# First-image load path reworked: raw token rows land in their ring chunks, new staging tiles, double-buffered DVE rows, pipelined ScalarE reorder and copy-in

A Trainium2 kernel in raw Bass, reviewed for correctness before it was run.

## The reference

~~~python
import numpy as np
import jax
import jax.numpy as jnp
def _softmax(x, axis=-1):
    return jax.nn.softmax(x, axis=axis)
def _gelu(x):
    return jax.nn.gelu(x, approximate=True)
def _silu(x):
    return jax.nn.silu(x)
def _sigmoid(x):
    return jax.nn.sigmoid(x)
def _layernorm(x, axis=-1, eps=1e-5):
    m = jnp.mean(x, axis=axis, keepdims=True)
    v = jnp.var(x, axis=axis, keepdims=True)
    return (x - m) / jnp.sqrt(v + eps)
def _scatter_add(tgt, idx, src, axis=0):
    return tgt.at[idx].add(src)
def _segment_sum(src, seg, n):
    return jax.ops.segment_sum(src, seg, n)
kernel_name = 'mk_conv_preact_d2_conv_nhwc512_5986df'
def setup_inputs(seed: int = 0):
    np.random.seed(seed)
    _w = jnp.asarray
    def _rec_inputs():
        import jax
        import jax.numpy as jnp
        _gk = jax.random.key(seed)
        x = -0.000125 + 0.9999 * jax.random.normal(jax.random.fold_in(_gk, 1), (8, 64, 128, 512), jnp.float32)
        return x
    x = _rec_inputs()
    def _L0_conv_setup():
        import jax, jax.numpy as jnp
        import numpy as np
        B, T1, T2, D, O = (8, 64, 128, 512, 512)
        key = jax.random.key(seed)
        k1, k2, k3 = jax.random.split(key, 3)
        X = jax.random.normal(k1, (B, T1, T2, D), dtype=jnp.float32)
        W = jax.random.normal(k2, (D, O), dtype=jnp.float32) * (1.0 / np.sqrt(D))
        b = jax.random.normal(k3, (O,), dtype=jnp.float32) * 0.01
        return {'X': X, 'W': W, 'b': b}
    _L0_conv_all = _L0_conv_setup()
    _L0_conv_in = {k: v for k, v in _L0_conv_all.items() if k in ('W', 'b', )}
    del _L0_conv_all
    def _L1_conv_setup():
        import jax, jax.numpy as jnp
        import numpy as np
        B, T1, T2, D, O = (8, 64, 128, 512, 512)
        key = jax.random.key(seed)
        k1, k2, k3 = jax.random.split(key, 3)
        X = jax.random.normal(k1, (B, T1, T2, D), dtype=jnp.float32)
        W = jax.random.normal(k2, (D, O), dtype=jnp.float32) * (1.0 / np.sqrt(D))
        b = jax.random.normal(k3, (O,), dtype=jnp.float32) * 0.01
        return {'X': X, 'W': W, 'b': b}
    _L1_conv_all = _L1_conv_setup()
    _L1_conv_in = {k: v for k, v in _L1_conv_all.items() if k in ('W', 'b', )}
    del _L1_conv_all
    return {
        "x": x,
        "L0_conv_W": _L0_conv_in["W"],
        "L0_conv_b": _L0_conv_in["b"],
        "L1_conv_W": _L1_conv_in["W"],
        "L1_conv_b": _L1_conv_in["b"],
    }
def reference(x, L0_conv_W, L0_conv_b, L1_conv_W, L1_conv_b):
    import jax
    import jax.numpy as jnp
    def _L0_conv_ref(X, W, b):
        import jax, jax.numpy as jnp
        import numpy as np
        B, T1, T2, D, O = (8, 64, 128, 512, 512)
        return jnp.tanh(jnp.einsum('btsd,do->btso', X, W) + b)
    def _L1_conv_ref(X, W, b):
        import jax, jax.numpy as jnp
        import numpy as np
        B, T1, T2, D, O = (8, 64, 128, 512, 512)
        return jnp.tanh(jnp.einsum('btsd,do->btso', X, W) + b)
    def _gn(v, G=32, eps=1e-5):
        B_, H_, W_, C_ = v.shape
        g = v.reshape(B_, H_, W_, G, C_ // G)
        m = jnp.mean(g, axis=(1, 2, 4), keepdims=True)
        s = jnp.var(g, axis=(1, 2, 4), keepdims=True)
        return ((g - m) / jnp.sqrt(s + eps)).reshape(v.shape)
    def _ln_c(v, eps=1e-6):
        m = jnp.mean(v, axis=-1, keepdims=True)
        s = jnp.var(v, axis=-1, keepdims=True)
        return (v - m) / jnp.sqrt(s + eps)
    def _ln_t(v, eps=1e-5):
        m = jnp.mean(v, axis=-1, keepdims=True)
        s = jnp.var(v, axis=-1, keepdims=True)
        return (v - m) / jnp.sqrt(s + eps)
    def _to_tokens(v):
        B_, H_, W_, C_ = v.shape
        return v.reshape(B_, H_ * W_, C_)
    def _from_tokens(t, like):
        return t.reshape(like.shape)
    x = x + _L0_conv_ref(_gn(x), L0_conv_W, L0_conv_b)
    x = x + _L1_conv_ref(_gn(x), L1_conv_W, L1_conv_b)
    return x
_drawn_inputs = setup_inputs
def setup_inputs(seed=0):
    import zlib
    import numpy as np
    out = dict(_drawn_inputs(seed))
    spreads = {}
    factors = {'L0_conv_b': 8.0, 'L1_conv_b': 8.0}
    for name, (base, spread) in spreads.items():
        noise = np.random.default_rng([zlib.crc32(name.encode()), seed]).standard_normal(out[name].shape)
        drawn = base * np.exp(spread * noise) if base else spread * noise
        out[name] = jnp.asarray(drawn.astype(out[name].dtype))
    for name, factor in factors.items():
        out[name] = (out[name] * factor).astype(out[name].dtype)
    return out
~~~

## The kernel before

This version passed the check below.

~~~python
from contextlib import ExitStack
import concourse.bass as bass
from concourse import mybir
F32 = mybir.dt.float32
F32R = mybir.dt.float32r
ALU = mybir.AluOpType
ACT = mybir.ActivationFunctionType
P = 128
IMAGES, HEIGHT, WIDTH, CHANNELS = 8, 64, 128, 512
GROUPS = 32
PER_GROUP = CHANNELS // GROUPS
EPS = 1e-5
LAYERS = 2
TOKENS = HEIGHT * WIDTH
KT = CHANNELS // P
CHUNK = 512
CHUNKS = TOKENS // CHUNK
UNITS = LAYERS * CHUNKS
LAST = CHUNKS - 1
STEPS = KT * KT
Q = 32
QUADS = P // Q
BLOCKS = CHUNK // Q
AT_EARLY = 4
AT_L1 = (8, 13, 17, 22)
AT_IN = (8, 13, 17, 22)
THREES = CHUNKS // 3
FIRST_TURNED = KT * (THREES + 1)
BN = 6
EARLY = CHUNKS - 2
BASE = 1
def preact_conv_stack(nc, x, w0, b0, w1, b1, out):
    def quads(a):
        return a.rearrange("n h w c -> n (h w) c").rearrange("n (j b i) (q d) -> n j q i b d", b=BLOCKS, i=Q, q=QUADS)
    x_quads, out_quads = quads(x), quads(out)
    x_tokens = x[0].rearrange("h w c -> (h w) c").rearrange("(j g p) c -> j p g c", g=KT, p=P)
    with ExitStack() as ctx:
        def sb(name, shape, dt=F32):
            return ctx.enter_context(nc.sbuf_tensor(name, shape, dt))
        def psum(name, shape):
            return ctx.enter_context(nc.psum_tensor(name, shape, F32))
        def sem(name):
            return ctx.enter_context(nc.semaphore(name))
        ring = sb("ring", [P, CHUNKS, KT, CHUNK])
        w_hi = sb("w_hi", [P, LAYERS, KT, CHANNELS], F32R)
        w_lo = sb("w_lo", [P, LAYERS, KT, CHANNELS], F32R)
        x_hi = sb("x_hi", [P, KT, CHUNK], F32R)
        x_lo = sb("x_lo", [P, KT, CHUNK], F32R)
        xn = sb("xn", [P, 2, CHUNK])
        th = sb("th", [P, KT, CHUNK])
        rows_in = sb("rows_in", [P, 2, BLOCKS, KT, Q])
        rows_out = sb("rows_out", [P, 2, BLOCKS, KT, Q])
        bias = sb("bias", [P, LAYERS, KT])
        group_mean = sb("group_mean", [P, P])
        stats = sb("stats", [P, KT, (CHUNKS + 1) * BN])
        early_agg = sb("early_agg", [P, KT, 2])
        minus_early = sb("minus_early", [P, KT])
        agg = sb("agg", [P, KT, 2])
        channel_var = sb("channel_var", [P, KT])
        moments = sb("moments", [P, KT, 2])
        minus_drift = sb("minus_drift", [P, KT])
        minus_mean = sb("minus_mean", [P, KT])
        var_eps = sb("var_eps", [P, KT])
        power = sb("power", [P, 1])
        rstd = sb("rstd", [P, KT])
        shift = sb("shift", [P, KT])
        scratch = rows_out[:, 0].rearrange("p b k i -> p (b k i)").rearrange("p (k c) -> p k c", k=KT)
        token_rows = [a.rearrange("p b k i -> p (b k i)").rearrange("p (g c) -> p g c", g=KT)
                      for a in (rows_in[:, 1], rows_out[:, 1])]
        tile_rows = [ring[:, LAST - 2], ring[:, LAST - 1]]
        identity = xn[:, 0, 0:P]
        w_raw = [th[:, :, :], scratch]
        acc = [[psum(f"acc{h}{o}", [P, CHUNK]) for o in range(KT)] for h in range(2)]
        early_sums = acc[0][KT - 1]
        moment_sums = acc[1][0]
        filled = sem("filled")
        identity_ready = sem("identity_ready")
        consts = sem("consts")
        w_come = [sem(f"w_come{l}") for l in range(LAYERS)]
        bias_come = sem("bias_come")
        w_high = sem("w_high")
        w_split = sem("w_split")
        rows_come = [sem(f"rows_come{i}") for i in range(2)]
        stored = [sem(f"stored{i}") for i in range(2)]
        first_come = [sem(f"first_come{i}") for i in range(3)]
        reordered = sem("reordered")
        transposed = sem("transposed")
        copied_in = sem("copied_in")
        turned_in = sem("turned_in")
        staged = sem("staged")
        turned_out = sem("turned_out")
        xn_ready = sem("xn_ready")
        hi_ready = sem("hi_ready")
        lo_ready = sem("lo_ready")
        steps_done = sem("steps_done")
        tanh_done = sem("tanh_done")
        added = sem("added")
        agg_ready = sem("agg_ready")
        parts_ready = sem("parts_ready")
        moments_ready = sem("moments_ready")
        moments_done = sem("moments_done")
        drift_kept = sem("drift_kept")
        var_ready = sem("var_ready")
        mean_ready = sem("mean_ready")
        early_ready = sem("early_ready")
        early_done = sem("early_done")
        early_kept = sem("early_kept")
        rstd_ready = sem("rstd_ready")
        shift_ready = sem("shift_ready")
        def used(u, k, by_output):
            return STEPS * u + ((KT - 1) * KT + k + 1 if by_output else KT * (k + 1))
        def summed(u, o, by_output):
            return STEPS * u + (KT * (o + 1) if by_output else (KT - 1) * KT + o + 1)
        def tanhs(u, o):
            return KT * (u + 1) + o + 1
        def loads(n, c):
            return CHUNKS // 2 * (n - 1) + c // 2 + 1 + (n if c % 2 == 0 else 0)
        def turns(n, c, k):
            return FIRST_TURNED + KT * (CHUNKS * (n - 1) + c) + k + 1
        def copies(m, k):
            return KT * (m + 2) + k + 1
        def w_parts(l, q):
            raw = w_raw[l].rearrange("p k (q o i) -> p q k o i", q=QUADS, i=Q)[:, q]
            hi, lo = (w[:, l].rearrange("p k (o q i) -> p q k o i", q=QUADS, i=Q)[:, q] for w in (w_hi, w_lo))
            return raw, hi, lo
        block = ctx.enter_context(nc.Block())
        @block.sync
        def _(sp):
            def load_half(n, c, half):
                for q in range(QUADS):
                    sp.dma_start(rows_in[Q * q:Q * q + Q, half].rearrange("i b k d -> i b (k d)"),
                                 x_quads[n, c, q]).then_inc(rows_come[half], 16)
            def load(n, c, half):
                sp.wait_ge(turned_in, turns(n, c - 2, KT - 1))
                load_half(n, c, half)
            def load_for_dve(j, first=False):
                if not first:
                    sp.wait_ge(turned_in, KT * j)
                for q in range(QUADS):
                    sp.dma_start(rows_in[Q * q:Q * q + Q, 0].rearrange("i b k d -> i b (k d)"),
                                 x_quads[0, 3 * j, q]).then_inc(first_come[2], 16)
            def load_for_pe(j, i, first=False):
                if not first:
                    sp.wait_ge(reordered, KT * (2 * j + i - 1))
                sp.dma_start(token_rows[i], x_tokens[3 * j + 1 + i]).then_inc(first_come[i], 16)
            def load_three(j, first=False):
                load_for_dve(j, first)
                load_for_pe(j, 0, first)
                load_for_pe(j, 1, first)
            def load_w(l, w, b):
                w_quads = w.rearrange("(q k i) o -> q i k o", q=QUADS, i=Q)
                b_quads = b.rearrange("(q k i) -> q i k", q=QUADS, i=Q)
                for q in range(QUADS):
                    sp.dma_start(w_raw[l][Q * q:Q * q + Q], w_quads[q]).then_inc(w_come[l], 16)
                    with nc.allow_non_contiguous_dma(reason="one bias value per partition"):
                        sp.dma_start(bias[Q * q:Q * q + Q, l, :], b_quads[q]).then_inc(bias_come, 16)
            def store(n, c, half):
                sp.wait_ge(turned_out, BASE + KT * (CHUNKS * n + c + 1))
                for q in range(QUADS):
                    sp.dma_start(out_quads[n, c, q], rows_out[Q * q:Q * q + Q, half]
                                 .rearrange("i b k d -> i b (k d)")).then_inc(stored[half], 16)
            def load_last_early(n, first=False):
                sp.wait_ge(turned_in, FIRST_TURNED if first else turns(n - 1, LAST - 1, KT - 1))
                load_half(n, LAST, 0)
            def exchange(n, more=True):
                sp.wait_ge(staged, KT * (n + 1))
                load_half(n + 1, 0, 0)
                load(n + 1, 1, 1)
                with sp.Fori(0, CHUNKS // 2 - 1) as pair:
                    for h in range(2):
                        store(n, 2 * pair + h, h)
                        load(n + 1, 2 * pair + h + 2, h)
                store(n, LAST - 1, 0)
                if more:
                    load_last_early(n + 2)
                store(n, LAST, 1)
            for h in range(2):
                sp.sem_inc(stored[h], BASE)
            load_three(0, first=True)
            load_w(0, w0, b0)
            load_w(1, w1, b1)
            with sp.Fori(1, THREES) as j:
                load_three(j)
            load_for_dve(THREES)
            load_last_early(1, first=True)
            with sp.Fori(0, IMAGES - 2) as n:
                exchange(n)
            exchange(IMAGES - 2, False)
            with sp.Fori(0, CHUNKS // 2) as pair:
                for h in range(2):
                    store(IMAGES - 1, 2 * pair + h, h)
            for h in range(2):
                sp.wait_ge(stored[h], BASE + 16 * QUADS * IMAGES * CHUNKS // 2)
        @block.gpsimd
        def _(pool):
            pool.memset(identity, 1.0).then_inc(filled, 1)
            pool.memset(group_mean[:, :], 1.0 / PER_GROUP).then_inc(filled, 1)
            pool.memset(power[:, :], -0.5).then_inc(consts, 1)
            pool.wait_ge(filled, 1)
            pool.affine_select(out=identity, in_=identity, compare_op=ALU.is_equal, fill=0.0, base=0,
                               pattern=[[-1, P]], channel_multiplier=1).then_inc(identity_ready, 1)
            pool.wait_ge(filled, 2)
            blocks = group_mean[:, :].rearrange("p (g i) -> p g i", i=PER_GROUP)
            pool.affine_select(out=blocks, in_=blocks, compare_op=ALU.is_ge, fill=0.0, base=0,
                               pattern=[[-PER_GROUP, P // PER_GROUP], [0, PER_GROUP]],
                               channel_multiplier=1).then_inc(filled, 1)
            pool.wait_ge(filled, 3)
            pool.affine_select(out=blocks, in_=blocks, compare_op=ALU.is_ge, fill=0.0, base=PER_GROUP - 1,
                               pattern=[[PER_GROUP, P // PER_GROUP], [0, PER_GROUP]],
                               channel_multiplier=-1).then_inc(consts, 1)
            pool.wait_ge(consts, 1)
            for l in range(LAYERS):
                for q in range(QUADS):
                    raw, hi, lo = w_parts(l, q)
                    pool.wait_ge(w_high, QUADS * l + q + 1)
                    pool.tensor_tensor(lo, raw, hi.bitcast(F32), ALU.subtract).then_inc(w_split, 1)
            def scale_and_shift(stage, k):
                pool.wait_ge(var_ready, KT * stage + k + 1)
                pool.tensor_tensor(rstd[:, k:k + 1], var_eps[:, k:k + 1], power[:, :], ALU.pow)\
                    .then_inc(rstd_ready, 1)
                pool.wait_ge(rstd_ready, KT * stage + k + 1)
                pool.wait_ge(mean_ready, KT * stage + k + 1)
                pool.tensor_tensor(shift[:, k:k + 1], minus_mean[:, k:k + 1], rstd[:, k:k + 1], ALU.mult)\
                    .then_inc(shift_ready, 1)
            def add(u, chunk, o):
                pool.wait_ge(tanh_done, tanhs(u, o))
                pool.tensor_tensor(th[:, o], ring[:, chunk, o], th[:, o], ALU.add).then_inc(added, 1)
            def image(n, more):
                for k in range(KT):
                    scale_and_shift(LAYERS * n + 1, k)
                u = UNITS * n + CHUNKS
                with pool.Fori(0, LAST) as c:
                    for o in range(KT):
                        add(u + c, c, o)
                for o in range(KT):
                    if more and o == KT - 1:
                        scale_and_shift(LAYERS * (n + 1), o)
                    add(u + LAST, LAST, o)
                    if more and o < KT - 1:
                        scale_and_shift(LAYERS * (n + 1), o)
            for k in range(KT):
                scale_and_shift(0, k)
            with pool.Fori(0, IMAGES - 1) as n:
                image(n, True)
            image(IMAGES - 1, False)
        @block.tensor
        def _(pe):
            def step(u, layer, by_output, h, s, first=False):
                o, k = divmod(s, KT) if by_output else (s % KT, s // KT)
                bank = acc[h][o][:, :]
                if o == 0:
                    pe.wait_ge(lo_ready, KT * u + k + 1)
                if k == 0 and not first:
                    pe.wait_ge(tanh_done, tanhs(u - 2, o))
                cols = slice(o * P, (o + 1) * P)
                pe.matmul(bank, w_lo[:, layer, k, cols], x_hi[:, k], start=(k == 0), stop=False)
                pe.matmul(bank, w_hi[:, layer, k, cols], x_lo[:, k], start=False, stop=False)
                pe.matmul(bank, w_hi[:, layer, k, cols], x_hi[:, k], start=False,
                          stop=(k == KT - 1)).then_inc(steps_done, 1)
            def early_means(stage, last=None):
                pe.wait_ge(early_ready, KT * stage + KT)
                if last is not None:
                    pe.wait_ge(tanh_done, tanhs(last - 1, KT - 1))
                pe.matmul(early_sums[:, 0:KT], group_mean[:, :], early_agg[:, :, 0], start=True, stop=True)\
                    .then_inc(early_done, 1)
            def group_moments(stage, k, last=None):
                pe.wait_ge(moments_ready, KT * stage + k + 1)
                if k:
                    pe.wait_ge(var_ready, KT * stage + k)
                elif last is not None:
                    pe.wait_ge(tanh_done, tanhs(last, 0))
                pe.matmul(moment_sums[:, 2 * k:2 * k + 2], group_mean[:, :], moments[:, k], start=True, stop=True)\
                    .then_inc(moments_done, 1)
            def unit(u, layer, by_output, h, between, first=False):
                for s in range(STEPS):
                    step(u, layer, by_output, h, s, first)
                    for what, *args in between.get(s, ()):
                        what(*args)
            def middle(n, layer):
                with pe.Fori(0, CHUNKS // 2 - 1) as pair:
                    for i in range(2):
                        j = 2 * pair + i + 1
                        unit(UNITS * n + CHUNKS * layer + j, layer, False, 1 - i, {})
            def layer0_first(n, first=False):
                stage = LAYERS * n
                if first:
                    between = {2: [(group_moments, 0, 2)], 6: [(group_moments, 0, 3)]}
                else:
                    between = {AT_IN[2] - STEPS: [(group_moments, stage, 2)], AT_IN[3] - STEPS: [(group_moments, stage, 3)]}
                unit(UNITS * n, 0, False, 0, between, first)
            def layer0_rest(n):
                middle(n, 0)
                stage = LAYERS * n + 1
                u = UNITS * n + LAST
                unit(u, 0, True, 1,
                     {AT_EARLY: [(early_means, stage, u)], AT_L1[0]: [(group_moments, stage, 0, u)],
                      AT_L1[1]: [(group_moments, stage, 1)]})
            def layer1(n, incoming):
                stage = LAYERS * n + 1
                unit(UNITS * n + CHUNKS, 1, False, 0,
                     {AT_L1[2] - STEPS: [(group_moments, stage, 2)], AT_L1[3] - STEPS: [(group_moments, stage, 3)]})
                middle(n, 1)
                u = UNITS * n + CHUNKS + LAST
                between = {}
                if incoming:
                    stage = LAYERS * (n + 1)
                    between = {AT_EARLY: [(early_means, stage, u)], AT_IN[0]: [(group_moments, stage, 0, u)],
                               AT_IN[1]: [(group_moments, stage, 1)]}
                unit(u, 1, True, 1, between)
            def transpose_chunk(m, i):
                pe.wait_ge(reordered, KT * (m + 1))
                for k in range(KT):
                    pe.wait_ge(copied_in, copies(m - 2, k))
                    for g in range(KT):
                        done = pe.transpose(acc[i][k][:, P * g:P * g + P], tile_rows[i][:, g, P * k:P * k + P],
                                            identity)
                    done.then_inc(transposed, 1)
            pe.wait_ge(identity_ready, 1)
            with pe.Fori(0, THREES) as j:
                for i in range(2):
                    transpose_chunk(2 * j + i, i)
            pe.wait_ge(copied_in, copies(2 * THREES - 1, KT - 1))
            pe.wait_ge(consts, 2)
            early_means(0)
            group_moments(0, 0)
            group_moments(0, 1)
            pe.wait_ge(w_split, LAYERS * QUADS)
            layer0_first(0, first=True)
            with pe.Fori(0, IMAGES - 1) as n:
                layer0_rest(n)
                layer1(n, True)
                layer0_first(n + 1)
            layer0_rest(IMAGES - 1)
            layer1(IMAGES - 1, False)
        @block.scalar
        def _(act):
            def normalize(u, chunk, k, first=False):
                if not first:
                    act.wait_ge(lo_ready, KT * u + k - 1)
                act.activation(xn[:, k % 2], ring[:, chunk, k], ACT.Identity, bias=shift[:, k:k + 1],
                               scale=rstd[:, k:k + 1]).then_inc(xn_ready, 1)
            def normalize_first(u, stage, k, first=False):
                act.wait_ge(shift_ready, KT * stage + k + 1)
                normalize(u, 0, k, first)
            def high(u, k, by_output, first=False):
                act.wait_ge(xn_ready, KT * u + k + 1)
                if not first:
                    act.wait_ge(steps_done, used(u - 1, k, by_output))
                act.activation(x_hi[:, k], xn[:, k % 2], ACT.Copy).then_inc(hi_ready, 1)
            def squash(u, n, layer, chunk, h, o, by_output, behind):
                act.wait_ge(steps_done, summed(u, o, by_output))
                if behind == 0:
                    act.wait_ge(added, KT * (u - 1) + o + 1)
                elif behind == 1:
                    act.wait_ge(turned_out, BASE + KT * (CHUNKS * n + chunk - 1) + o + 1)
                act.activation(th[:, o], acc[h][o][:, :], ACT.Tanh, bias=bias[:, layer, o:o + 1])\
                    .then_inc(tanh_done, 1)
            def prepare(u, chunk):
                normalize(u, chunk, 0)
                normalize(u, chunk, 1)
                high(u, 0, False)
                high(u, 1, False)
                normalize(u, chunk, 2)
                high(u, 2, False)
            def squash_all(u, n, layer, chunk, next_chunk, h, behind):
                for o in range(KT):
                    if o == 1:
                        normalize(u + 1, next_chunk, KT - 1)
                    if o == KT - 1:
                        high(u + 1, KT - 1, False)
                    squash(u, n, layer, chunk, h, o, False, behind)
            def middle(n, layer):
                with act.Fori(0, CHUNKS // 2 - 1) as pair:
                    for i in range(2):
                        c = 2 * pair + i + 1
                        u = UNITS * n + CHUNKS * layer + c
                        prepare(u + 1, c + 1)
                        squash_all(u, n, layer, c, c + 1, 1 - i, layer)
            def first_unit(u, n, layer, first=False):
                high(u, KT - 1, True, first)
                prepare(u + 1, 1)
                squash_all(u, n, layer, 0, 1, 0, None if first else 1 - layer)
            def layer0_rest(n):
                middle(n, 0)
                u, stage = UNITS * n + LAST, LAYERS * n + 1
                squash(u, n, 0, LAST, 1, 0, True, 0)
                squash(u, n, 0, LAST, 1, 1, True, 0)
                normalize_first(u + 1, stage, 0)
                squash(u, n, 0, LAST, 1, 2, True, 0)
                high(u + 1, 0, True)
                normalize_first(u + 1, stage, 1)
                squash(u, n, 0, LAST, 1, 3, True, 0)
                high(u + 1, 1, True)
                normalize_first(u + 1, stage, 2)
                high(u + 1, 2, True)
                normalize_first(u + 1, stage, 3)
            def layer1(n, incoming):
                first_unit(UNITS * n + CHUNKS, n, 1)
                middle(n, 1)
                u, stage = UNITS * n + CHUNKS + LAST, LAYERS * (n + 1)
                if not incoming:
                    for o in range(KT):
                        squash(u, n, 1, LAST, 1, o, True, 1)
                    return
                squash(u, n, 1, LAST, 1, 0, True, 1)
                squash(u, n, 1, LAST, 1, 1, True, 1)
                normalize_first(u + 1, stage, 0)
                high(u + 1, 0, True)
                squash(u, n, 1, LAST, 1, 2, True, 1)
                normalize_first(u + 1, stage, 1)
                high(u + 1, 1, True)
                normalize_first(u + 1, stage, 2)
                high(u + 1, 2, True)
                normalize_first(u + 1, stage, 3)
                squash(u, n, 1, LAST, 1, 3, True, 1)
            def copy_in(begin, end):
                with act.Fori(begin, end) as j:
                    for i in range(2):
                        act.wait_ge(first_come[i], 16 * (j + 1))
                        for g in range(KT):
                            act.activation(tile_rows[i][:, g].rearrange("p (k q d) -> p k q d", k=KT, q=QUADS),
                                           token_rows[i][:, g].rearrange("p (q k d) -> p k q d", k=KT, q=QUADS),
                                           ACT.Copy).then_inc(reordered, 1)
                    for i in range(2):
                        act.wait_ge(transposed, KT * (2 * j + i + 1))
                        for k in range(KT):
                            act.activation(ring[:, 3 * j + 1 + i, k], acc[i][k][:, :], ACT.Copy)\
                                .then_inc(copied_in, 1)
            act.sem_inc(tanh_done, KT)
            act.sem_inc(copied_in, 2 * KT)
            copy_in(0, 2)
            act.wait_ge(bias_come, 16 * LAYERS * QUADS)
            for l in range(LAYERS):
                act.wait_ge(w_come[l], 16 * QUADS)
                for q in range(QUADS):
                    raw, hi, _ = w_parts(l, q)
                    act.activation(hi, raw, ACT.Copy).then_inc(w_high, 1)
            copy_in(2, THREES)
            for k in range(KT):
                normalize_first(0, 0, k, first=(k < 2))
                if k < KT - 1:
                    high(0, k, True, first=True)
            first_unit(0, 0, 0, first=True)
            with act.Fori(0, IMAGES - 1) as n:
                layer0_rest(n)
                layer1(n, True)
                first_unit(UNITS * (n + 1), n + 1, 0)
            layer0_rest(IMAGES - 1)
            layer1(IMAGES - 1, False)
        @block.vector
        def _(dve):
            def low(u, k):
                dve.wait_ge(hi_ready, KT * u + k + 1)
                dve.tensor_tensor(x_lo[:, k], xn[:, k % 2], x_hi[:, k].bitcast(F32), ALU.subtract)\
                    .then_inc(lo_ready, 1)
            def add(u, chunk, o):
                dve.wait_ge(tanh_done, tanhs(u, o))
                dve.tensor_tensor(ring[:, chunk, o], ring[:, chunk, o], th[:, o], ALU.add).then_inc(added, 1)
            def turn_out(u, n, chunk, half, o):
                dve.wait_ge(added, KT * u + o + 1)
                if o == 0:
                    dve.wait_ge(stored[half], BASE + 8 * QUADS * (CHUNKS * n + chunk - half))
                dve.transpose(rows_out[:, half, :, o, :], th[:, o].rearrange("p (b i) -> p b i", i=Q))\
                    .then_inc(turned_out, 1)
            def stats_of_sum(u, chunk, o):
                dve.wait_ge(added, KT * u + o + 1)
                dve.bn_stats(stats[:, o, bass.ds(chunk * BN, BN)], ring[:, chunk, o])
            def turn_in(n, chunk, half, k):
                if k == 0:
                    dve.wait_ge(rows_come[half], 16 * QUADS * loads(n, chunk))
                dve.wait_ge(added, KT * (UNITS * (n - 1) + CHUNKS + chunk) + k + 1)
                dve.transpose(ring[:, chunk, k].rearrange("p (b i) -> p b i", i=Q), rows_in[:, half, :, k, :])\
                    .then_inc(turned_in, 1)
            def stats_of_input(n, chunk, k):
                dve.wait_ge(turned_in, turns(n, chunk, k))
                dve.bn_stats(stats[:, k, bass.ds((chunk + 1) * BN, BN)], ring[:, chunk, k])
            def first_turn_in(chunk):
                dve.wait_ge(first_come[2], 16 * QUADS * (chunk // 3 + 1))
                dve.transpose(ring[:, chunk].rearrange("p k (b i) -> p k b i", i=Q),
                              rows_in[:, 0].rearrange("p b k i -> p k b i")).then_inc(turned_in, KT)
            def first_stats(chunk, k):
                j, i = divmod(chunk, 3)
                if i:
                    dve.wait_ge(copied_in, copies(2 * j + i - 1, k))
                else:
                    dve.wait_ge(turned_in, KT * j + k + 1)
                dve.bn_stats(stats[:, k, (chunk + 1) * BN:(chunk + 2) * BN], ring[:, chunk, k])
            def stage_last(n):
                dve.wait_ge(rows_come[0], 16 * QUADS * (loads(n, 0) - 1))
                dve.wait_ge(stored[0], BASE + 8 * QUADS * CHUNKS * (n - 1))
                for k in range(KT):
                    dve.transpose(scratch[:, k].rearrange("p (b i) -> p b i", i=Q), rows_in[:, 0, :, k, :])\
                        .then_inc(staged, 1)
                for k in range(KT):
                    dve.wait_ge(staged, KT * (n - 1) + k + 1)
                    dve.bn_stats(stats[:, k, CHUNKS * BN:(CHUNKS + 1) * BN], scratch[:, k])
            def aggregate_early(base):
                dve.drain()
                for k in range(KT):
                    dve.bn_aggr(early_agg[:, k], stats[:, k, base * BN:(base + EARLY) * BN]).then_inc(early_ready, 1)
            def keep_early(stage):
                dve.wait_ge(early_done, stage + 1)
                dve.tensor_scalar(minus_early[:, :], early_sums[:, 0:KT], -1.0, None, ALU.mult)\
                    .then_inc(early_kept, 1)
            def channel_moments(stage, k, base):
                dve.drain()
                dve.bn_aggr(agg[:, k], stats[:, k, base * BN:(base + CHUNKS) * BN]).then_inc(agg_ready, 1)
                if k == 0:
                    dve.wait_ge(early_kept, stage + 1)
                dve.wait_ge(agg_ready, KT * stage + k + 1)
                dve.tensor_tensor(moments[:, k, 0:1], agg[:, k, 0:1], minus_early[:, k:k + 1], ALU.add)\
                    .then_inc(parts_ready, 1)
                dve.tensor_scalar(channel_var[:, k:k + 1], agg[:, k, 1:2], EPS, None, ALU.add)\
                    .then_inc(parts_ready, 1)
                dve.wait_ge(parts_ready, 2 * (KT * stage + k + 1))
                dve.scalar_tensor_tensor(moments[:, k, 1:2], moments[:, k, 0:1], moments[:, k, 0:1],
                                         channel_var[:, k:k + 1], ALU.mult, ALU.add).then_inc(moments_ready, 1)
            def group_variance(stage, k):
                dve.wait_ge(moments_done, KT * stage + k + 1)
                dve.tensor_scalar(minus_drift[:, k:k + 1], moment_sums[:, 2 * k:2 * k + 1], -1.0, None, ALU.mult)\
                    .then_inc(drift_kept, 1)
                dve.wait_ge(drift_kept, KT * stage + k + 1)
                dve.scalar_tensor_tensor(var_eps[:, k:k + 1], minus_drift[:, k:k + 1], moment_sums[:, 2 * k:2 * k + 1],
                                         moment_sums[:, 2 * k + 1:2 * k + 2], ALU.mult, ALU.add).then_inc(var_ready, 1)
                dve.tensor_tensor(minus_mean[:, k:k + 1], minus_drift[:, k:k + 1], minus_early[:, k:k + 1], ALU.add)\
                    .then_inc(mean_ready, 1)
            def first_unit(u, n, layer, first=False):
                low(u, KT - 1)
                if layer == 0 and not first:
                    for o in range(KT):
                        turn_out(u - 1, n - 1, LAST, 1, o)
                        turn_in(n, LAST, 1, o)
                        if o:
                            low(u + 1, o - 1)
                else:
                    for k in range(KT - 1):
                        low(u + 1, k)
            def layer0_middle(n, begin, end):
                with dve.Fori(begin, end) as pair:
                    for i in range(2):
                        c = 2 * pair + i + 1
                        u = UNITS * n + c
                        add(u - 1, c - 1, 0)
                        add(u - 1, c - 1, 1)
                        low(u, KT - 1)
                        add(u - 1, c - 1, 2)
                        add(u - 1, c - 1, 3)
                        stats_of_sum(u - 1, c - 1, 0)
                        stats_of_sum(u - 1, c - 1, 1)
                        low(u + 1, 0)
                        stats_of_sum(u - 1, c - 1, 2)
                        stats_of_sum(u - 1, c - 1, 3)
                        low(u + 1, 1)
                        low(u + 1, 2)
            def layer0_rest(n, incoming):
                half = (CHUNKS // 2 - 1) // 2
                layer0_middle(n, 0, half)
                if incoming:
                    stage_last(n + 1)
                layer0_middle(n, half, CHUNKS // 2 - 1)
                u, stage = UNITS * n + LAST, LAYERS * n + 1
                aggregate_early(0)
                add(u - 1, LAST - 1, 0)
                stats_of_sum(u - 1, LAST - 1, 0)
                add(u - 1, LAST - 1, 1)
                low(u, KT - 1)
                add(u - 1, LAST - 1, 2)
                add(u - 1, LAST - 1, 3)
                keep_early(stage)
                add(u, LAST, 0)
                stats_of_sum(u, LAST, 0)
                channel_moments(stage, 0, 0)
                stats_of_sum(u - 1, LAST - 1, 1)
                group_variance(stage, 0)
                add(u, LAST, 1)
                stats_of_sum(u, LAST, 1)
                channel_moments(stage, 1, 0)
                stats_of_sum(u - 1, LAST - 1, 2)
                group_variance(stage, 1)
                low(u + 1, 0)
                add(u, LAST, 2)
                stats_of_sum(u, LAST, 2)
                channel_moments(stage, 2, 0)
                low(u + 1, 1)
                group_variance(stage, 2)
                add(u, LAST, 3)
                stats_of_sum(u - 1, LAST - 1, 3)
                stats_of_sum(u, LAST, 3)
                channel_moments(stage, 3, 0)
                low(u + 1, 2)
                group_variance(stage, 3)
            def layer1(n, incoming):
                first_unit(UNITS * n + CHUNKS, n, 1)
                for c in range(1, LAST):
                    u, h = UNITS * n + CHUNKS + c, (c - 1) % 2
                    turn_out(u - 1, n, c - 1, h, 0)
                    low(u, KT - 1)
                    if incoming:
                        turn_in(n + 1, c - 1, h, 0)
                    turn_out(u - 1, n, c - 1, h, 1)
                    if incoming:
                        turn_in(n + 1, c - 1, h, 1)
                        stats_of_input(n + 1, c - 1, 0)
                    low(u + 1, 0)
                    turn_out(u - 1, n, c - 1, h, 2)
                    if incoming:
                        turn_in(n + 1, c - 1, h, 2)
                        stats_of_input(n + 1, c - 1, 1)
                    low(u + 1, 1)
                    turn_out(u - 1, n, c - 1, h, 3)
                    if incoming:
                        turn_in(n + 1, c - 1, h, 3)
                        stats_of_input(n + 1, c - 1, 2)
                    low(u + 1, 2)
                    if incoming:
                        stats_of_input(n + 1, c - 1, 3)
                u, stage = UNITS * n + CHUNKS + LAST, LAYERS * (n + 1)
                if not incoming:
                    turn_out(u - 1, n, LAST - 1, 0, 0)
                    low(u, KT - 1)
                    for o in range(1, KT):
                        turn_out(u - 1, n, LAST - 1, 0, o)
                    for o in range(KT):
                        turn_out(u, n, LAST, 1, o)
                    return
                low(u, KT - 1)
                aggregate_early(1)
                turn_out(u - 1, n, LAST - 1, 0, 0)
                keep_early(stage)
                for k in range(KT):
                    if k == 1:
                        turn_out(u - 1, n, LAST - 1, 0, 1)
                        group_variance(stage, 0)
                    elif k == 2:
                        turn_out(u - 1, n, LAST - 1, 0, 2)
                        group_variance(stage, 1)
                        low(u + 1, 0)
                    elif k == 3:
                        low(u + 1, 1)
                        group_variance(stage, 2)
                    turn_in(n + 1, LAST - 1, 0, k)
                    stats_of_input(n + 1, LAST - 1, k)
                    channel_moments(stage, k, 1)
                low(u + 1, 2)
                group_variance(stage, 3)
                turn_out(u - 1, n, LAST - 1, 0, 3)
            dve.sem_inc(turned_out, BASE)
            for c in range(LAST - 1):
                if c % 3 == 0:
                    first_turn_in(c)
                for k in range(KT):
                    first_stats(c, k)
            aggregate_early(1)
            first_turn_in(LAST)
            for k in range(KT):
                if k == 0:
                    keep_early(0)
                first_stats(LAST - 1, k)
                if k:
                    group_variance(0, k - 1)
                first_stats(LAST, k)
                channel_moments(0, k, 1)
                if k:
                    low(0, k - 1)
            group_variance(0, KT - 1)
            dve.wait_ge(w_split, LAYERS * QUADS)
            first_unit(0, 0, 0, first=True)
            with dve.Fori(0, IMAGES - 1) as n:
                layer0_rest(n, True)
                layer1(n, True)
                first_unit(UNITS * (n + 1), n + 1, 0)
            layer0_rest(IMAGES - 1, False)
            layer1(IMAGES - 1, False)
def kernel(**inputs):
    import numpy as _np
    import concourse.bacc as _bacc
    from concourse import mybir as _mybir
    from concourse.bass_utils import run_bass_kernel_spmd as _run
    nc = _bacc.Bacc("TRN2", target_bir_lowering=False, num_devices=1, dynamic_dma_scratch_size=1024)
    arrays, args = {}, []
    for name in ("x", "L0_conv_W", "L0_conv_b", "L1_conv_W", "L1_conv_b"):
        a = _np.ascontiguousarray(inputs[name])
        arrays[f"in_{name}"] = a
        args.append(nc.dram_tensor(f"in_{name}", a.shape, _mybir.dt.from_np(a.dtype), kind="ExternalInput").ap())
    shape = (IMAGES, HEIGHT, WIDTH, CHANNELS)
    args.append(nc.dram_tensor("out", shape, _mybir.dt.float32, kind="ExternalOutput").ap())
    preact_conv_stack(nc, *args)
    result = _run(nc, [arrays], core_ids=[0])
    return result.results[0]["out"]
~~~

## The change

The change deepens prefetch for the first image. PE-path token rows are loaded straight into the ring chunk they will finally occupy, so up to four such loads can be in flight, and both halves of `rows_in` become a double buffer for the DVE path. ScalarE reorders tile m+1 before copying out tile m, so TensorE already has a reordered tile while ScalarE copies tile m. The two reordered tiles now live in `rows_out[:, 1]` and in the ring's last chunk, which is filled last.

~~~diff
--- before.py
+++ after.py
@@ -64,11 +64,11 @@
         power = sb("power", [P, 1])
         rstd = sb("rstd", [P, KT])
         shift = sb("shift", [P, KT])
         scratch = rows_out[:, 0].rearrange("p b k i -> p (b k i)").rearrange("p (k c) -> p k c", k=KT)
-        token_rows = [a.rearrange("p b k i -> p (b k i)").rearrange("p (g c) -> p g c", g=KT)
-                      for a in (rows_in[:, 1], rows_out[:, 1])]
-        tile_rows = [ring[:, LAST - 2], ring[:, LAST - 1]]
+        tile_rows = [a.rearrange("p (g c) -> p g c", g=KT)
+                     for a in (rows_out[:, 1].rearrange("p b k i -> p (b k i)"),
+                               ring[:, LAST].rearrange("p k t -> p (k t)"))]
         identity = xn[:, 0, 0:P]
         w_raw = [th[:, :, :], scratch]
         acc = [[psum(f"acc{h}{o}", [P, CHUNK]) for o in range(KT)] for h in range(2)]
         early_sums = acc[0][KT - 1]
@@ -81,9 +81,10 @@
         w_high = sem("w_high")
         w_split = sem("w_split")
         rows_come = [sem(f"rows_come{i}") for i in range(2)]
         stored = [sem(f"stored{i}") for i in range(2)]
-        first_come = [sem(f"first_come{i}") for i in range(3)]
+        dve_rows_come = [sem(f"dve_rows_come{i}") for i in range(2)]
+        pe_rows_come = [sem(f"pe_rows_come{i}") for i in range(4)]
         reordered = sem("reordered")
         transposed = sem("transposed")
         copied_in = sem("copied_in")
         turned_in = sem("turned_in")
@@ -118,8 +119,10 @@
         def turns(n, c, k):
             return FIRST_TURNED + KT * (CHUNKS * (n - 1) + c) + k + 1
         def copies(m, k):
             return KT * (m + 2) + k + 1
+        def pe_chunk(m):
+            return 3 * (m // 2) + 1 + m % 2
         def w_parts(l, q):
             raw = w_raw[l].rearrange("p k (q o i) -> p q k o i", q=QUADS, i=Q)[:, q]
             hi, lo = (w[:, l].rearrange("p k (o q i) -> p q k o i", q=QUADS, i=Q)[:, q] for w in (w_hi, w_lo))
             return raw, hi, lo
@@ -132,22 +135,23 @@
                                  x_quads[n, c, q]).then_inc(rows_come[half], 16)
             def load(n, c, half):
                 sp.wait_ge(turned_in, turns(n, c - 2, KT - 1))
                 load_half(n, c, half)
-            def load_for_dve(j, first=False):
-                if not first:
-                    sp.wait_ge(turned_in, KT * j)
+            def load_for_dve(j):
+                if j > 1:
+                    sp.wait_ge(turned_in, KT * (j - 1))
                 for q in range(QUADS):
-                    sp.dma_start(rows_in[Q * q:Q * q + Q, 0].rearrange("i b k d -> i b (k d)"),
-                                 x_quads[0, 3 * j, q]).then_inc(first_come[2], 16)
-            def load_for_pe(j, i, first=False):
-                if not first:
-                    sp.wait_ge(reordered, KT * (2 * j + i - 1))
-                sp.dma_start(token_rows[i], x_tokens[3 * j + 1 + i]).then_inc(first_come[i], 16)
-            def load_three(j, first=False):
-                load_for_dve(j, first)
-                load_for_pe(j, 0, first)
-                load_for_pe(j, 1, first)
+                    sp.dma_start(rows_in[Q * q:Q * q + Q, j % 2].rearrange("i b k d -> i b (k d)"),
+                                 x_quads[0, 3 * j, q]).then_inc(dve_rows_come[j % 2], 16)
+            def load_for_pe(m):
+                if m > 3:
+                    sp.wait_ge(reordered, KT * (m - 3))
+                c = pe_chunk(m)
+                sp.dma_start(ring[:, c], x_tokens[c]).then_inc(pe_rows_come[m % 4], 16)
+            def load_three(j):
+                load_for_dve(j)
+                load_for_pe(2 * j)
+                load_for_pe(2 * j + 1)
             def load_w(l, w, b):
                 w_quads = w.rearrange("(q k i) o -> q i k o", q=QUADS, i=Q)
                 b_quads = b.rearrange("(q k i) -> q i k", q=QUADS, i=Q)
                 for q in range(QUADS):
@@ -175,13 +179,13 @@
                     load_last_early(n + 2)
                 store(n, LAST, 1)
             for h in range(2):
                 sp.sem_inc(stored[h], BASE)
-            load_three(0, first=True)
-            load_w(0, w0, b0)
-            load_w(1, w1, b1)
-            with sp.Fori(1, THREES) as j:
+            for j in range(THREES):
                 load_three(j)
+                if j == 1:
+                    load_w(0, w0, b0)
+                    load_w(1, w1, b1)
             load_for_dve(THREES)
             load_last_early(1, first=True)
             with sp.Fori(0, IMAGES - 2) as n:
                 exchange(n)
@@ -412,31 +416,35 @@
                 normalize_first(u + 1, stage, 2)
                 high(u + 1, 2, True)
                 normalize_first(u + 1, stage, 3)
                 squash(u, n, 1, LAST, 1, 3, True, 1)
-            def copy_in(begin, end):
-                with act.Fori(begin, end) as j:
-                    for i in range(2):
-                        act.wait_ge(first_come[i], 16 * (j + 1))
-                        for g in range(KT):
-                            act.activation(tile_rows[i][:, g].rearrange("p (k q d) -> p k q d", k=KT, q=QUADS),
-                                           token_rows[i][:, g].rearrange("p (q k d) -> p k q d", k=KT, q=QUADS),
-                                           ACT.Copy).then_inc(reordered, 1)
-                    for i in range(2):
-                        act.wait_ge(transposed, KT * (2 * j + i + 1))
-                        for k in range(KT):
-                            act.activation(ring[:, 3 * j + 1 + i, k], acc[i][k][:, :], ACT.Copy)\
-                                .then_inc(copied_in, 1)
+            def reorder(m):
+                act.wait_ge(pe_rows_come[m % 4], 16 * (m // 4 + 1))
+                rows = ring[:, pe_chunk(m)]
+                for g in range(KT):
+                    act.activation(tile_rows[m % 2][:, g].rearrange("p (k q d) -> p k q d", k=KT, q=QUADS),
+                                   rows[:, g].rearrange("p (q k d) -> p k q d", k=KT, q=QUADS),
+                                   ACT.Copy).then_inc(reordered, 1)
+            def copy_in(m):
+                for k in range(KT):
+                    act.wait_ge(transposed, KT * m + k + 1)
+                    act.activation(ring[:, pe_chunk(m), k], acc[m % 2][k][:, :], ACT.Copy).then_inc(copied_in, 1)
             act.sem_inc(tanh_done, KT)
             act.sem_inc(copied_in, 2 * KT)
-            copy_in(0, 2)
+            reorder(0)
+            for m in range(4):
+                reorder(m + 1)
+                copy_in(m)
             act.wait_ge(bias_come, 16 * LAYERS * QUADS)
             for l in range(LAYERS):
                 act.wait_ge(w_come[l], 16 * QUADS)
                 for q in range(QUADS):
                     raw, hi, _ = w_parts(l, q)
                     act.activation(hi, raw, ACT.Copy).then_inc(w_high, 1)
-            copy_in(2, THREES)
+            for m in range(4, 2 * THREES):
+                if m + 1 < 2 * THREES:
+                    reorder(m + 1)
+                copy_in(m)
             for k in range(KT):
                 normalize_first(0, 0, k, first=(k < 2))
                 if k < KT - 1:
                     high(0, k, True, first=True)
@@ -474,11 +482,12 @@
             def stats_of_input(n, chunk, k):
                 dve.wait_ge(turned_in, turns(n, chunk, k))
                 dve.bn_stats(stats[:, k, bass.ds((chunk + 1) * BN, BN)], ring[:, chunk, k])
             def first_turn_in(chunk):
-                dve.wait_ge(first_come[2], 16 * QUADS * (chunk // 3 + 1))
+                j = chunk // 3
+                dve.wait_ge(dve_rows_come[j % 2], 16 * QUADS * (j // 2 + 1))
                 dve.transpose(ring[:, chunk].rearrange("p k (b i) -> p k b i", i=Q),
-                              rows_in[:, 0].rearrange("p b k i -> p k b i")).then_inc(turned_in, KT)
+                              rows_in[:, j % 2].rearrange("p b k i -> p k b i")).then_inc(turned_in, KT)
             def first_stats(chunk, k):
                 j, i = divmod(chunk, 3)
                 if i:
                     dve.wait_ge(copied_in, copies(2 * j + i - 1, k))
~~~

## The check

The check is the build for the chip, then a run in the instruction-level simulator with its race detector on. The run must end, and the outputs must be finite and agree with the reference within bounds. The ways it can end:

A. it passes
B. a data race: two accesses to the same memory (SBUF, PSUM or DRAM) that nothing orders, a PSUM bank conflict among them
C. a semaphore race: a wait that different increments can meet, or an increment or clear that is not ordered with a wait and can change what the wait sees
D. deadlock or hang: instructions wait on each other for ever, whether the build finds the cycle, the simulator stops, or the run times out
E. NaN or inf turns up in an output or on the way
F. wrong values: finite, but they differ from the reference by more than the check allows
G. a read of memory that was never written or still holds another tile's data, or an access out of bounds
H. the build refuses the kernel: no space, an operand or instruction that the hardware rules do not allow, or a check of the builder such as low-precision accumulation
I. the chip stops the program with an error

## The review, before the run

The first image has 16 chunks. DVE takes 0, 3, 6, 9, 12 and 15. The PE path takes m = 0..9 with `pe_chunk(m)` = 1, 2, 4, 5, 7, 8, 10, 11, 13, 14. Everything after the first image is unchanged apart from buffer hand-over.

**Raw rows in `ring[:, pe_chunk(m)]`.** The DMA writes them, ScalarE's `reorder(m)` reads them, and `copy_in(m)` overwrites them. The overwrite waits for `transposed >= KT * m + k + 1`. TensorE reaches that count only after `reordered >= KT * (m + 1)`, so all four reads are complete. Safe.

**`pe_rows_come`.** Load m waits for `reordered >= KT * (m - 3)`, meaning tile m-4 was consumed, before it reuses the same semaphore. Waits are 16, 32 and 48, with one DMA each. Safe.

**`dve_rows_come` and `rows_in`.** Load j waits for `turned_in >= KT * (j - 1)`, so turn j-2 is finished. Waits are 64, 128 and 192 against four DMAs of 16 each. `load(1, 1, 1)` waits for `turns(1, -1, 3)` = 24, which covers the last read of half 1. `load_last_early` also waits for 24. Safe.

**PSUM banks.** `transpose_chunk(m)` waits for `copies(m - 2, k)`, and the initial 8 covers m = 0 and 1. The finer per-k wait in `copy_in` matches the single increment on the last of four in-order transposes. Safe.

**Deadlock.** SP's waits were followed in order. Load pe(8) sits behind dve(4), which needs `turned_in` 12, hence copies of m = 2 and 3. `copy_in(3)` follows `reorder(4)`, whose load needs only `turned_in` 4 and `reordered` 4. Weights are issued before any SP wait. No cycle found.

**`tile_rows` reuse between reorders.** `reorder(m+1)` overwrites the tile of m-1. `copy_in(m-1)` came earlier on ScalarE and waited for all four `transposed` counts of m-1. Safe.

**`tile_rows[0]` = `rows_out[:, 1]`.** Its last reader is m = 8. The next writer is a layer-1 `turn_out`, long after DVE has waited for the copies of m = 8. `w_raw[1]` is half 0, so it does not overlap.

**`tile_rows[1]` = `ring[:, LAST]`.** This place deserves the least trust. Odd tiles stage here, and the last is m = 9 (chunk 14). DVE's final turn, `first_turn_in(LAST)`, writes the same bytes. Its orderings are:
- Its own wait is `dve_rows_come[1] >= 192`. That load waited for `turned_in >= 16`, and SP had earlier waited for `reordered >= 24`. Neither concerns tile 9.
- DVE's program order puts it after `for c in range(LAST - 1)`, so chunks 0..13. The strongest wait there is `first_stats(13, 3)`: `copied_in >= copies(8, 3)` = 44. This proves `transposed >= 36`, which is tile 8 only.
- `aggregate_early(1)` only drains DVE itself.
- The wait that would cover tile 9 is in `first_stats(LAST - 1, k)`, `copies(9, k)` = 45..48. It comes after `first_turn_in(LAST)`.

ScalarE's write of tile 9 precedes `copy_in(8)` and is ordered. TensorE's sixteen reads `tile_rows[1][:, g, P * k:P * k + P]` are not. They may start once `reordered` is 40 and `copied_in` reaches `copies(7, k)`, so they run while ScalarE copies tile 8 and DVE takes its last early statistics.

The k-outer, g-inner order revisits every g region up to the last group, so a DVE write to region 0 can precede its final read. Nothing orders that TensorE read with the DVE write. The old staging in chunks 13 and 14 did not have this: those chunks were overwritten by ScalarE itself, after waiting for the transposes.

If the detector did not report it, chunk 14 could receive chunk 15's data and give wrong values.

**Layouts and dtypes.** `x_tokens[c]` and `ring[:, c]` are both [128, 4, 512] fp32. The reorder and transpose access patterns are unchanged. No uninitialised read was found, SBUF use does not grow, and three semaphores are added.

Chances: A 4%, B 88%, C 2%, D 1%, E 0.5%, F 3%, G 0.5%, H 0.5%, I 0.5%.

Forecast: B

## The result

The version failed with a data race.

~~~text
RaceCondition: Single-core race (core 0)
WRITE(ring) without proper synchronization with prior op READ(ring) which is PE instruction #145, but this WRITE is only synchronized with PE instructions through #144.
Prior Instruction I-952 :  PE Matmult wait:S[copied_in]>=R[PE_tmp_949] out=[dt.float32@acc10_set:[[512, 128], [1, 128]]] in=[dt.float32@xn_set:[[1024, 128], [1, 128]], dt.float32@ring_set+30720:[[32768, 128], [1, 128]]] start_tensor_calc=True stop_tensor_calc=True is_transpose=True tile_size=(128, 128) tile_position=(0, 0) 
Current Instruction I-3890 : DVE StreamTranspose out=[dt.float32@ring_set+30720:[[32768, 128], [1, 2048]]] in=[dt.float32@rows_in_set+2048:[[4096, 128], [32, 4], [128, 16], [1, 32]]]  update:S[turned_in]+=4
~~~

## The repair

A later version passed the same check. Against the failing version:

~~~diff
--- before.py
+++ after.py
@@ -485,6 +485,8 @@
             def first_turn_in(chunk):
                 j = chunk // 3
                 dve.wait_ge(dve_rows_come[j % 2], 16 * QUADS * (j // 2 + 1))
+                if chunk == LAST:
+                    dve.wait_ge(transposed, KT * 2 * THREES)
                 dve.transpose(ring[:, chunk].rearrange("p k (b i) -> p k b i", i=Q),
                               rows_in[:, j % 2].rearrange("p b k i -> p k b i")).then_inc(turned_in, KT)
             def first_stats(chunk, k):
~~~

## Why

**The fault.** The change moves the second reorder buffer onto the ring's last chunk. `tile_rows[1]` becomes `ring[:, LAST].rearrange("p k t -> p (k t)")`. ScalarE writes that buffer in `reorder(m)` for odd m, and TensorE reads it in `transpose_chunk`. DVE also writes those bytes, for the first time in `first_turn_in(LAST)`. No line orders that DVE write after TensorE's last reads.

**The two instructions.** The current instruction writes `ring_set+30720`, 2048 elements per partition. A chunk is 4 × 512 = 2048 elements, and 15 × 2048 = 30720, so this is chunk 15. Its source `rows_in_set+2048` is half 1, which is `j % 2` for j = 5. Its update is `turned_in` += 4. So it is `first_turn_in(LAST)`.

The prior instruction reads 128 columns at the same offset into `acc10`, which is `acc[1][0]`. That is k = 0, g = 0 of an odd tile.

**The arithmetic of #144 and #145.** Each tile takes KT × KT = 16 transposes, and the tensor block issues no matmul before them. Nine tiles, m = 0..8, give 144. If the tool counts these from 1, #145 is the first transpose of tile 9, which fits `acc10` and offset 30720.

DVE's knowledge stops at #144 for this reason:
- In code order DVE runs chunks 0..13, then `aggregate_early(1)`, then `first_turn_in(LAST)`.
- The strongest wait before the turn is in `first_stats(13, 3)`. There j = 4 and i = 1, so m = 8, and it asks for `copies(8, 3)` = 4 × 10 + 4 = 44.
- ScalarE reaches 44 in `copy_in(8)`, after `transposed` >= 4 × 8 + 4 = 36. That proves tiles 0..8 and nothing of tile 9.

The wait inside `first_turn_in` does not help. Value 192 on `dve_rows_come[1]` says the rows arrived. SP issued that load after `turned_in` >= 16 and, earlier, `reordered` >= 24, neither of which concerns tile 9.

The wait that covers tile 9 is `copies(9, k)` in `first_stats(LAST - 1, k)`. It comes after the turn.

**Why the earlier version was free of this.** Its staging tiles were chunks 13 and 14. For the last pair those were overwritten by ScalarE's own `copy_in`, after a wait on `transposed` for that very tile. DVE's turn wrote chunk 15, which nothing staged in.

**The repair.** The two added lines make DVE wait, for chunk 15 only, until `transposed` >= KT × 2 × THREES = 40. TensorE adds 4 per tile over ten tiles, so 40 is the full total, reached when the last group of tile 9 completes. Each increment sits on the last transpose of its k group, and matmuls complete in program order, so all sixteen reads of tile 9 are then over.

This is a cure. The wait puts a real completion between the read and the write. It closes no cycle: tile 9 needs `reordered` = 40 and `copies(7, k)`, and neither needs the last turn. The passing run agrees. Both added lines serve the repair, with the `if` confining the wait to the one chunk used as staging.

**Not settled.** The detector reports a missing order. It does not show that the write actually overtook a read in that run, nor how wide the timing margin was.

## On a chip

It could do harm: the Trainium skill's architecture overview says that engines run in parallel and synchronise only through semaphores, so DVE may overwrite chunk 15 while TensorE still reads tile 9 there. Chunk 14 would then silently receive some of chunk 15's data. By the code, TensorE may begin tile 9 before ScalarE finishes copying tile 8, while DVE must wait for that copy, so there may be a margin that hides the fault; no chip run is shown.

## The review in hindsight

The review was right in letter and cause. The deciding step was to list what orders `first_turn_in(LAST)` and put a number on it: "`copied_in >= copies(8, 3)` = 44. This proves `transposed >= 36`, which is tile 8 only." The tool's "through #144" fits the same boundary, 9 × 16 transposes.

It also found the waits that cover tile 9, `copies(9, k)`, of which the last, k = 3, covers all its reads, and saw that they stand after the write. Its comparison with the old staging in chunks 13 and 14 explains why the earlier version passed. Its finding that ScalarE's write of tile 9 was ordered left TensorE's read as the only open pair, and that is the pair reported.

## What to carry to other kernels

When a staging buffer moves onto memory that later receives real data, list the last reader of the staging use and the first writer of the final use, and find the wait that orders exactly those two. A wait on an earlier tile's count does not by itself cover the next tile's reads, so compute the value and see which tile it reaches. Check too that the covering wait stands before the write in the writer's own program order; here it stood a few lines after. A semaphore that says the source data arrived does not by itself say that the destination is free.
